# A change to a kernel

A Trainium2 kernel in raw Bass. Each change is traced through the code before it is run; then its result is given, and at the end why.

## The inputs

From the reference program:

~~~python
kernel_name = 'mk_prb_d1_jaxref_r8_dc11f1'
_drawn_inputs = setup_inputs
def setup_inputs(seed: int=0):
    np.random.seed(seed)
    _w = jnp.asarray
    def _L0_attn_setup():
        import jax, jax.numpy as jnp
        import numpy as np
        D_MODEL = 128
        SCALE = float(np.sqrt(D_MODEL))
        key = jax.random.key(seed)
        k1, k2, k3 = jax.random.split(key, 3)
        input_data = jax.random.normal(k1, (4, 256, D_MODEL), dtype=jnp.float32)
        qk = jax.random.normal(k2, (D_MODEL, D_MODEL), dtype=jnp.float32) / SCALE
        ov = jax.random.normal(k3, (D_MODEL, D_MODEL), dtype=jnp.float32) / SCALE
        return {'input_data': input_data, 'qk': qk, 'ov': ov}
    _L0_attn_in = _L0_attn_setup()
    def _L0_ffn_setup():
        import jax, jax.numpy as jnp
        import numpy as np
        B, S, D, F, E = (8, 128, 128, 512, 8)
        EPS = 1e-05
        key = jax.random.key(seed)
        ks = jax.random.split(key, 4)
        s = 0.02
        return {'input_features': jax.random.normal(ks[0], (B, S, D), jnp.float32), 'centroids': jax.random.normal(ks[1], (E, D), jnp.float32) * 0.1, 'ln_g': jnp.ones((E, D), jnp.float32), 'ln_b': jnp.zeros((E, D), jnp.float32), 'w1': jax.random.normal(ks[2], (E, D, F), jnp.float32) * s, 'b1': jnp.zeros((E, F), jnp.float32), 'w2': jax.random.normal(ks[3], (E, F, D), jnp.float32) * s, 'b2': jnp.zeros((E, D), jnp.float32)}
    _L0_ffn_in = _L0_ffn_setup()
    _d = {'L0_attn_input_data': _L0_attn_in['input_data'], 'L0_attn_qk': _L0_attn_in['qk'], 'L0_attn_ov': _L0_attn_in['ov'], 'L0_ffn_centroids': _L0_ffn_in['centroids'], 'L0_ffn_ln_g': _L0_ffn_in['ln_g'], 'L0_ffn_ln_b': _L0_ffn_in['ln_b'], 'L0_ffn_w1': _L0_ffn_in['w1'], 'L0_ffn_b1': _L0_ffn_in['b1'], 'L0_ffn_w2': _L0_ffn_in['w2'], 'L0_ffn_b2': _L0_ffn_in['b2']}
    _x0 = _d['L0_attn_input_data']
    _d['L0_attn_input_data'] = jax.random.normal(jax.random.fold_in(jax.random.key(seed), 1), (2, 2048, 128), dtype=_x0.dtype)
    del _x0
    return _d
def setup_inputs(seed=0):
    import zlib
    import numpy as np
    out = dict(_drawn_inputs(seed))
    spreads = {'L0_ffn_ln_g': (1.0, 0.6),
     'L0_ffn_ln_b': (0.0, 2.0),
     'L0_ffn_b1': (0.0, 0.635),
     'L0_ffn_b2': (0.0, 0.1)}
    factors = {}
    for name, (base, spread) in spreads.items():
        noise = np.random.default_rng([zlib.crc32(name.encode()), seed]).standard_normal(out[name].shape)
        drawn = base * np.exp(spread * noise) if base else spread * noise
        out[name] = jnp.asarray(drawn.astype(out[name].dtype))
    for name, factor in factors.items():
        out[name] = (out[name] * factor).astype(out[name].dtype)
    return out
~~~

## The kernel

This version passes the check below. Parts that the changes do not touch are left out, as marked.

~~~python
import concourse.bass as bass
from concourse import mybir
from contextlib import ExitStack
F32 = mybir.dt.float32
F16 = mybir.dt.float16
BF16 = mybir.dt.bfloat16
I32 = mybir.dt.int32
U32 = mybir.dt.uint32
ALU = mybir.AluOpType
ACT = mybir.ActivationFunctionType
AX = mybir.AxisListType
P = 128
EPS = 1e-5
W_SCALE = 16.0
QK_SCALE = 64.0
SHIFT = 32.0
MASK = -1e30
LAST = P - 1
def flat(ap):
    return ap.rearrange("p a b -> p (a b)")
def build(nc, x, qk, ov, cent, ln_g, ln_b, w1, b1, w2, b2, sorted_x, sorted_y, out):
    B, S, D = x.shape
    E, _, F = w1.shape
    assert D == P
    N = B * S
    NT = N // P
    GT = 4
    GW = GT * P
    NG = N // GW
    NQ = 4
    BG = S // GW
    BT = S // P
    FC = F // P
    FT = 2
    FW = FT * P
    NS = NT // FT + E
    UNITS = [GT * (g + 1) for g in range(BG)]
    STEPS = sum(UNITS)
    SCALE = float(D) ** -0.5
    x_t = x.rearrange("b (t p) d -> p (b t) d", p=P)
    out_t = out.rearrange("b (t p) d -> p (b t) d", p=P)
    with ExitStack() as ctx:
        def sb(name, shape, dt=F32):
            return ctx.enter_context(nc.sbuf_tensor(name, shape, dt))
        def sem(name):
            return ctx.enter_context(nc.semaphore(name))
        x_sb = sb("x_sb", [P, NT, P])
        xn = sb("xn", [P, NT, P])
        yg = xn
        xa_hi = sb("xa_hi", [P, NT, P], F16)
        xa_lo = sb("xa_lo", [P, NT, P], F16)
        x2 = sb("x2", [P, NT, 2 * P], F16)
# ... lines 53 to 58 left out
        b1_sb = sb("b1_sb", [2 * E, F])
        b1_hi = sb("b1_hi", [2 * E, F], F16)
        b1_hl = sb("b1_hl", [2 * E, F], F16)
        pick_b1 = sb("pick_b1", [2 * E, E, P], F16)
        pick_wide = sb("pick_wide", [2 * E, E, P], F16)
        x2_f = sb("x2_f", [P, 2, GT, P])
        w1_hl = sb("w1_hl", [P, E, 2 * F], F16)
        w2_hl = sb("w2_hl", [P, E, 2 * F], F16)
        b2_sb = sb("b2_sb", [2, E * P])
        b2_hi = sb("b2_hi", [2, E * P], F16)
        b2_lo = sb("b2_lo", [2, E * P])
        b2_hl = sb("b2_hl", [2, E * P], F16)
        small = sb("small", [3 * 8, P])
        smallT = sb("smallT", [P, 3 * 8])
        cent_hi = sb("cent_hi", [P, E], F16)
# ... lines 74 to 83 left out
        CT = sb("CT", [P, P])
# ... lines 85 to 106 left out
        base = sb("base", [P, E])
# ... lines 108 to 113 left out
        tile_e = sb("tile_e", [1, NS + 4], I32)
# ... lines 115 to 117 left out
        neg_max = sb("neg_max", [P, GT, P], F16)
# ... lines 119 to 125 left out
        h_hi = sb("h_hi", [P, 2, FC * FW], F16)
        h_lo = sb("h_lo", [P, 2, FC * FW], F16)
        y_sb = sb("y_sb", [P, 2, FT * P])
        row16 = sb("row16", [2, P], F16)
        psum = ctx.enter_context(nc.psum_tensor("psum", [P, 8, 512], F32))
        bank = [psum[:, i, :] for i in range(8)]
        s_xin = [sem(f"s_xin{i}") for i in range(NQ)]
# ... lines 133 to 148 left out
        s_basep = sem("s_basep")
        s_x2hi = sem("s_x2hi")
        s_xahi = sem("s_xahi")
        s_xalo = sem("s_xalo")
        s_kp = sem("s_kp")
        s_khi = sem("s_khi")
        s_klo = sem("s_klo")
# ... lines 156 to 162 left out
        s_Ae = sem("s_Ae")
        s_w1p = sem("s_w1p")
        s_w1hi = sem("s_w1hi")
# ... lines 166 to 197 left out
        s_out = sem("s_out")
        s_yal = sem("s_yal")
        s_halves = sem("s_halves")
        s_b2hi = sem("s_b2hi")
        s_b1hi = sem("s_b1hi")
        s_b1 = sem("s_b1")
        s_choose = sem("s_choose")
        s_sort = sem("s_sort")
        s_blocks = sem("s_blocks")
        s_base = sem("s_base")
        s_cntc = sem("s_cntc")
        s_b2 = sem("s_b2")
        s_dve_roots = sem("s_dve_roots")
        s_x2lo = sem("s_x2lo")
        s_Aw = sem("s_Aw")
        s_amax = sem("s_amax")
        def tile(t, i, n=P):
            return flat(t[:, bass.ds(i, 1), :])
        def most(t, g):
            return t[:, bass.ds(g * GT, GT), 0:LAST]
        xn_g, hi_g, lo_g, x_g = (t[:].rearrange("p (g t) d -> p g (t d)", t=GT) for t in (xn, xa_hi, xa_lo, x_sb))
        w1_flat, w2_flat = (flat(t[:]) for t in (w1_hl, w2_hl))
        hidden_ps = [psum[:, 2 * u:2 * u + 2, :].rearrange("p a b -> p (a b)") for u in range(2)]
        def cols(t, i, n=GW):
            return t[:, bass.ds(i * n, n)]
        def wait(eng, s, n):
            if not isinstance(n, int) or n > 0:
                eng.wait_ge(s, n)
        LAGS = 4
        class Tick:
            def __init__(self, reg, n):
                self.reg, self.n = reg, n
            def __add__(self, k):
                return Tick(self.reg, self.n + k)
            def __sub__(self, k):
                return Tick(self.reg, self.n - k)
        def of(t):
            return t.n if isinstance(t.reg, int) else t.reg + t.n
        def par(t):
            return t.n % 2
        def is_in(t):
            return not isinstance(t.reg, int) or 0 <= t.n < NG
        def ticks(eng, tick):
            for n in range(LAGS):
                tick(Tick(0, n))
            with eng.Fori(LAGS // 2, NG // 2) as r:
                for u in range(2):
                    tick(Tick(r * 2, u))
            for n in range(NG, NG + LAGS + 1):
                tick(Tick(0, n))
        DIAG_UNITS = ((0, 1), (2, 3, 4), (5, 6, 7), ())
        wide = [P, NT, E]
        def linked(eng, s):
            steps = [0]
            def link(ins):
                steps[0] += 1
                ins.then_inc(s, 1)
                eng.wait_ge(s, steps[0])
            return link
        def choose_experts(eng):
            link = linked(eng, s_choose)
            eng.wait_ge(s_affp, NG)
            link(eng.tensor_copy(flat(aff[:]), bank[7][:, 0:NT * E]))
            eng.tensor_reduce(amax[:], aff[:], AX.X, ALU.max).then_inc(s_amax, 1)
            eng.wait_ge(s_amax, 1)
            link(eng.tensor_tensor(hit[:], aff[:], amax[:, :].unsqueeze(2).broadcast_to(wide), ALU.is_equal))
            link(eng.tensor_tensor(hit[:], hit[:], rank_w[:, :].unsqueeze(1).broadcast_to(wide), ALU.mult))
            link(eng.tensor_reduce(posf[:], hit[:], AX.X, ALU.max))
            link(eng.tensor_tensor(onehot[:], hit[:], posf[:, :].unsqueeze(2).broadcast_to(wide), ALU.is_equal))
            eng.tensor_copy(onehot16[:], onehot[:]).then_inc(s_onehot, 1)
        def block_experts(eng):
            eng.wait_ge(s_base, 1)
            link = linked(eng, s_blocks)
            link(eng.tensor_tensor(slot_hit[:], slot[:], base[0:1, :].unsqueeze(1).broadcast_to([1, NS, E]), ALU.is_ge))
            link(eng.tensor_reduce(tile_ef[:], slot_hit[:], AX.X, ALU.add))
            eng.tensor_scalar(tile_e[:, 0:NS], tile_ef[:], -1.0, None, ALU.add).then_inc(s_tile_e, 1)
# ... lines 274 to 304 left out
        def _(sp):
            for g in range(NG):
                sp.dma_start(x_sb[:, g * GT:(g + 1) * GT, :], x_t[:, g * GT:(g + 1) * GT, :]).then_inc(s_xin[g * NQ // NG], 16)
            for dst, src in ((b1_sb[0:E, :], b1), (b1_sb[E:2 * E, :], b1),
                             (b2_sb[0:1, :], b2.rearrange("(o e) f -> o (e f)", o=1)),
                             (b2_sb[1:2, :], b2.rearrange("(o e) f -> o (e f)", o=1))):
                sp.dma_start(dst, src).then_inc(s_bias, 16)
            for e in range(E):
                wait(sp, s_w1p, e - 1)
                sp.dma_start(w1_raw[:, e % 2, :], w1[e, :, :]).then_inc(s_wl[0][e % 2], 16)
                for f in range(2 * e, min(2 * e + 2, E)):
# ... lines 316 to 324 left out
            def block_of(t, k):
                return (t[bass.ds(k, 1), :, :, :]).rearrange("k p t d -> p (k t) d")
            def load_sorted(k, u):
                sp.dma_start(xs_sb[:, u, :, :], block_of(src, k)).then_inc(s_xs[u], 16)
            def store_sorted(k, u):
                sp.wait_ge(s_ysb, k + 1)
                sp.dma_start(block_of(dst, k), y_sb[:, u, :].rearrange("p (t d) -> p t d", d=P)).then_inc(s_yst[u], 16)
            def move(k, u):
                if not isinstance(k, int) or k < NS:
                    wait(sp, s_tr, k - 1)
                    load_sorted(k, u)
                if not isinstance(k, int) or k >= 4:
                    store_sorted(k - 4, u)
# ... lines 338 to 352 left out
        def _(pool):
# ... lines 354 to 363 left out
            pool.affine_select(out=CT[:], in_=CT[:], compare_op=ALU.is_gt, fill=0.0, base=LAST,
                               pattern=[[-1, P]], channel_multiplier=0).then_inc(s_core, 1)
            for dst, value in ((xa_hi[:, :, LAST:P], 1.0), (xa_lo[:, :, LAST:P], 0.0), (x2[:, :, LAST:P], 1.0),
                               (x2[:, :, 2 * P - 1:2 * P], 0.0), (neg_max[:], 0.0), (row16[:], W_SCALE),
                               (pick_wide[:], 0.0), (tile_e[:], 0)):
                pool.memset(dst, value).then_inc(s_const, 1)
            pool.iota(rank_w[:], pattern=[[-1, E]], base=E, channel_multiplier=0,
                      allow_small_or_imprecise_dtypes=True).then_inc(s_const, 1)
            pool.iota(slot[:], pattern=[[1, NS], [0, E]], base=0, channel_multiplier=0,
                      allow_small_or_imprecise_dtypes=True).then_inc(s_const, 1)
            pool.affine_select(out=ident16[:], in_=onesf[:], compare_op=ALU.is_equal, fill=0.0, base=0,
                               pattern=row, channel_multiplier=-1).then_inc(s_const, 1)
# ... lines 376 to 381 left out
                               pattern=[[-1, P]], channel_multiplier=1).then_inc(s_const, 1)
            pool.affine_select(out=mask_kq[:], in_=zero[:, 0:P], compare_op=ALU.is_ge, fill=MASK, base=0,
                               pattern=row, channel_multiplier=-1).then_inc(s_const, 1)
            n = 15
            pool.wait_ge(s_const, n)
            for k, first_row in enumerate((0, -E)):
                pool.affine_select(out=pick_wide[:], in_=pick_wide[:], compare_op=ALU.not_equal, fill=1.0 / W_SCALE,
                                   base=first_row, pattern=[[-1, E], [0, P]], channel_multiplier=1).then_inc(s_const, 1)
                pool.wait_ge(s_const, n + 1 + k)
            pool.affine_select(out=pick_b1[:], in_=pick_wide[:], compare_op=ALU.is_ge, fill=0.0, base=-LAST,
                               pattern=[[0, E], [1, P]], channel_multiplier=0).then_inc(s_const, 1)
            def tick(t):
                if is_in(t):
                    pool.wait_ge(s_xa, of(t) + 1)
                    u = par(t)
                    if is_in(t - 2):
                        wait(pool, s_x2lo, of(t) - 1)
                    r2 = rs[:, 1, bass.ds(of(t) * GT, GT)].unsqueeze(2).broadcast_to([P, GT, P])
                    pool.tensor_tensor(out=x2_f[:, u, :, :],
                                       in0=xn[:, bass.ds(of(t) * GT, GT), :], in1=r2, op=ALU.mult).then_inc(s_x2f, 1)
                if is_in(t - 1):
                    g = of(t - 1)
                    pool.wait_ge(s_xahi, g + 1)
                    pool.tensor_tensor(out=most(xa_lo, g), in0=most(xn, g), in1=most(xa_hi, g),
                                       op=ALU.subtract).then_inc(s_xalo, 1)
                    pool.wait_ge(s_x2hi, g + 1)
                    to = x2[:, bass.ds(g * GT, GT), :]
                    pool.tensor_tensor(out=to[:, :, P:2 * P - 1], in0=x2_f[:, 1 - par(t), :, 0:LAST],
                                       in1=to[:, :, 0:LAST], op=ALU.subtract).then_inc(s_x2lo, 1)
                if isinstance(t.reg, int) and t.n < E // 2:
                    for e in range(2 * t.n, 2 * t.n + 2):
                        pool.wait_ge(s_w2hi, e + 1)
                        pool.tensor_tensor(out=w2_hl[:, e, F:2 * F], in0=w2_raw[:, e % 2, :], in1=w2_hl[:, e, 0:F],
                                           op=ALU.subtract).then_inc(s_w2lo, 1)
            ticks(pool, tick)
            def base(b):
                with pool.Fori(b * BG, (b + 1) * BG) as g:
                    pool.tensor_tensor(out=tile(x_g, g, GW), in0=tile(x_g, g, GW), in1=tile(xn_g, g, GW),
                                       op=ALU.add).then_inc(s_basep, 1)
# ... lines 421 to 437 left out
            with pool.Fori(0, NG - 1) as g:
                y = yg[:, bass.ds(g * GT, GT), :]
                pool.tensor_tensor(out=y, in0=y, in1=alpha[:, bass.ds(g * GT, GT)].unsqueeze(2).broadcast_to([P, GT, P]),
                                   op=ALU.mult).then_inc(s_yal, 1)
                pool.wait_ge(s_yal, g + 1)
                pool.wait_ge(s_att, g * 2 + 2)
                pool.tensor_tensor(out=tile(x_g, g, GW), in0=tile(x_g, g, GW), in1=tile(yg_g, g, GW),
                                   op=ALU.add).then_inc(s_sum, 1)
        N_CONST = 18
        N_SMALL = 5
        H = NT // NQ
        @block.vector
        def _(v):
            chain = [0]
            def link(ins):
                chain[0] += 1
                ins.then_inc(s_dve, 1)
                v.wait_ge(s_dve, chain[0])
            def statistics(h):
                v.wait_ge(s_xin[h], 16 * NG // NQ)
                for t in range(h * H, (h + 1) * H):
                    v.bn_stats(stats[:, t, :], x_sb[:, t, :]).then_inc(s_bn, 1)
                v.wait_ge(s_bn, (h + 1) * H)
                for t in range(h * H, (h + 1) * H):
                    v.bn_aggr(mv[:, t, :], stats[:, t, :]).then_inc(s_ag, 1)
                v.wait_ge(s_ag, (h + 1) * H)
            def variances(h):
                a = slice(h * H, (h + 1) * H)
                var = mv[:, a, 1:2].rearrange("p a b -> p (a b)")
                link(v.tensor_scalar(vs[:, 0, 0, a], var, EPS, None, ALU.add))
                link(v.reciprocal(nw[:, 0, 0, a], vs[:, 0, 0, a]))
                link(v.tensor_tensor(nw[:, 0, 1, a], nw[:, 0, 0, a], var, ALU.mult))
                v.tensor_scalar(vs[:, 0, 1, a], nw[:, 0, 1, a], EPS, None, ALU.add).then_inc(s_dve_roots, 1)
            def inverse_roots(h):
                a = slice(h * H, (h + 1) * H)
                v.wait_ge(s_actc, h + 1)
                v.wait_ge(s_dve_roots, h + 1)
                link(v.reciprocal(rs[:, :, a], vs[:, 1, :, a]))
                link(v.tensor_tensor(nw[:, 0, :, a], rs[:, :, a], rs[:, :, a], ALU.mult))
                link(v.tensor_tensor(nw[:, 1, :, a], nw[:, 0, :, a], vs[:, 0, :, a], ALU.mult))
                link(v.tensor_scalar(nw[:, 0, :, a], nw[:, 1, :, a], -0.5, 1.5, ALU.mult, ALU.add))
                link(v.tensor_tensor(rs[:, :, a], rs[:, :, a], nw[:, 0, :, a], ALU.mult))
# ... lines 480 to 485 left out
            v.tensor_copy(ovC[:, 0:P], bank[2][:, 0:P]).then_inc(s_smallc, 1)
            v.tensor_copy(ovC[:, P:P + 1], ident[:, LAST:P]).then_inc(s_smallc, 1)
            inverse_roots(0)
            v.wait_ge(s_const, N_CONST)
            def folded():
                v.wait_ge(s_small, 2)
                v.tensor_scalar(G_hi[:], bank[3][:, 0:P], QK_SCALE, None, ALU.mult).then_inc(s_halves, 1)
                v.tensor_scalar(cent_hi[:], bank[4][:, 0:E], QK_SCALE, None, ALU.mult).then_inc(s_halves, 1)
                v.wait_ge(s_halves, 2)
                v.scalar_tensor_tensor(out=G_lo[:], in0=bank[3][:, 0:P], scalar=QK_SCALE, in1=G_hi[:],
                                       op0=ALU.mult, op1=ALU.subtract).then_inc(s_smallc, 1)
                v.scalar_tensor_tensor(out=cent_lo[:], in0=bank[4][:, 0:E], scalar=QK_SCALE, in1=cent_hi[:],
                                       op0=ALU.mult, op1=ALU.subtract).then_inc(s_smallc, 1)
            def b1_halves():
                v.wait_ge(s_b1hi, 1)
                link(v.scalar_tensor_tensor(out=b1_hl[:], in0=b1_sb[:], scalar=W_SCALE, in1=b1_hi[:],
                                            op0=ALU.mult, op1=ALU.subtract))
                v.tensor_copy(b1_hl[0:E, :], b1_hi[0:E, :]).then_inc(s_b1, 1)
            def tick(t):
                if is_in(t):
                    g, grp = of(t), [P, GT, P]
                    on = bass.ds(g * GT, GT)
                    to = xn[:, on, :]
                    if isinstance(g, int):
                        for i in range(g * GT, (g + 1) * GT):
                            ins = v.tensor_scalar(xn[:, i, :], x_sb[:, i, :], mv[:, i, 0:1], rs[:, 0, i:i + 1],
                                                  ALU.subtract, ALU.mult)
                        ins.then_inc(s_xa, 1)
                    else:
                        v.tensor_tensor(to, x_sb[:, on, :], mv[:, on, 0:1].broadcast_to(grp), ALU.subtract).then_inc(s_centred, 1)
                        v.wait_ge(s_centred, g - (LAGS - 1))
                        v.tensor_tensor(to, to, rs[:, 0, on].unsqueeze(2).broadcast_to(grp), ALU.mult).then_inc(s_xa, 1)
                if is_in(t - 2):
                    g = of(t - 2)
                    v.wait_ge(s_w1hi, g + 1)
                    v.scalar_tensor_tensor(out=tile(w1_hl, g)[:, F:2 * F], in0=bank[5 + par(t)][:], scalar=W_SCALE,
                                           in1=tile(w1_hl, g)[:, 0:F], op0=ALU.mult, op1=ALU.subtract).then_inc(s_w1lo, 1)
                if is_in(t):
                    g = of(t)
                    A = A_e[:, par(t), :]
                    v.tensor_scalar(A, CT[:], smallT[:, bass.ds(g + E, 1)], None, ALU.mult).then_inc(s_Aw, 1)
                    v.wait_ge(s_Aw, g + 1)
                    v.tensor_copy(A[:, LAST:P], smallT[:, bass.ds(g + 2 * E, 1)]).then_inc(s_Ae, 1)
                if is_in(t - 4):
                    g = of(t - 4)
                    v.wait_ge(s_qhi, g + 1)
                    v.scalar_tensor_tensor(out=cols(qT_lo, g), in0=bank[2 + par(t)][:], scalar=1.0 / QK_SCALE,
                                           in1=cols(qT_hi, g), op0=ALU.mult, op1=ALU.subtract).then_inc(s_qlo, 1)
                if isinstance(t.reg, int) and t.n == 0:
                    folded()
                    b1_halves()
                if isinstance(t.reg, int) and t.n < NQ:
                    if t.n:
                        inverse_roots(t.n)
                    if t.n + 1 < NQ:
                        statistics(t.n + 1)
                        variances(t.n + 1)
            ticks(v, tick)
            v.wait_ge(s_b2hi, 1)
            link(v.scalar_tensor_tensor(out=b2_lo[:], in0=b2_sb[:], scalar=W_SCALE, in1=b2_hi[:],
                                        op0=ALU.mult, op1=ALU.subtract))
            link(v.tensor_copy(b2_hl[:], b2_lo[:]))
            v.tensor_copy(b2_hl[0:1, :], b2_hi[0:1, :]).then_inc(s_b2, 1)
            def reduce_unit(n, where, i, c, width):
                v.wait_ge(s_max_mm, n + 1)
                v.tensor_reduce(row_max[:, i, c:c + 1] if isinstance(c, int) else row_max[:, i, bass.ds(c, 1)],
                                bank[where][:, 0:width], AX.X, ALU.max).then_inc(s_max, 1)
            def row_maxima(b, g, units_done):
                v.wait_ge(s_max, units_done)
                if g:
                    link(v.tensor_reduce(row_m[:], row_max[:, :, 0:g + 1], AX.X, ALU.max))
                    m = row_m[:]
                else:
                    m = row_max[:, :, 0]
                v.tensor_scalar(neg_max[:, :, LAST], m, -1.0, SHIFT, ALU.mult, ALU.add).then_inc(s_neg, 1)
            def shift(b, g, where=5):
                v.wait_ge(s_negT, b * BG + g + 1)
                q = qT_hi[96:P, (b * BG + g) * GW:(b * BG + g + 1) * GW]
                v.tensor_tensor(q, q, bank[where][96:P, :], ALU.add).then_inc(s_shift, 1)
            def weights_low(n, par, off):
                v.wait_ge(s_exp, n + 1)
                wait(v, s_pvlo, n - 1)
                v.tensor_tensor(p_lo[:, par, off:GW], p_sb[:, par, off:GW], p_hi[:, par, off:GW],
                                ALU.subtract).then_inc(s_plo, 1)
# ... lines 570 to 582 left out
            def first_maxima():
                for i in range(GT):
                    reduce_unit(i, 2 + i % 2, i, 0, (i + 1) * P)
                row_maxima(0, 0, GT)
                choose_experts(v)
                shift(0, 0)
            def turned(k, u):
                v.wait_ge(s_tr, k + 1)
                v.tensor_copy(x2T[:, u, :], bank[6][:].bitcast(F16)[:, 0:2 * FW]).then_inc(s_x2T, 1)
            def sigmoids():
                v.wait_ge(s_actc, NQ + 1)
                link(v.tensor_scalar(eneg[:], eneg[:], 1.0, None, ALU.add))
                link(v.reciprocal(alpha[:], eneg[:]))
# ... lines 596 to 600 left out
                    def unit(k):
                        i, c = k % GT, g + k // GT
                        reduce_unit(u0 + g * GT + k, 2 + i % 2, i, c, GW if c == g else (i + 1) * P)
                    def chunk(c, first=False):
                        for i in range(GT):
                            if more:
                                reduce_unit(c * GT + (u0 + i), 2 + i % 2, i, c, GW)
                            weights_low(c * GT + (n0 + i), i % 2, 0)
                            if first and i == 0:
                                quotients(b, g - 1)
                                if b == 0 and g == BG - 1:
                                    block_experts(v)
                                    sigmoids()
# ... lines 614 to 636 left out
                def lows(k, u):
                    v.wait_ge(s_hhi, k + 1)
                    v.scalar_tensor_tensor(out=h_lo[:, u, :], in0=hidden_ps[u], scalar=0.0, in1=h_hi[:, u, :],
                                           op0=ALU.max, op1=ALU.subtract).then_inc(s_hlo, 1)
                def block(m, u, before=(), between=()):
                    static = isinstance(m, int)
                    for f in before:
                        f()
                    if not (static and m + 3 >= NS):
                        turned(m + 3, 1 - u)
                    for f in between:
                        f()
                    if not (static and m + 2 >= NS):
                        lows(m + 2, u)
# ... lines 651 to 667 left out
            def last_group():
                v.wait_ge(s_gath, 16 * NT)
                v.wait_ge(s_att, 2 * NG)
                for i in range((NG - 1) * GT, NT):
                    ins = v.scalar_tensor_tensor(out=x_sb[:, i, :], in0=yg[:, i, :], scalar=alpha[:, i:i + 1],
                                                 in1=x_sb[:, i, :], op0=ALU.mult, op1=ALU.add)
                ins.then_inc(s_sum_last, 1)
# ... lines 675 to 680 left out
        def _(a):
# ... lines 682 to 684 left out
            def roots(h):
                t = slice(h * H, (h + 1) * H)
                a.wait_ge(s_dve_roots, h + 1)
                a.activation(vs[:, 1, :, t], vs[:, 0, :, t], ACT.Sqrt).then_inc(s_actc, 1)
            roots(0)
            a.wait_ge(s_bias, 16 * 4)
            a.activation(b1_hi[:], b1_sb[:], ACT.Copy, scale=W_SCALE).then_inc(s_b1hi, 1)
            def tick(t):
                if is_in(t):
                    g = of(t)
                    a.wait_ge(s_xa, g + 1)
                    a.activation(most(xa_hi, g), most(xn, g), ACT.Copy).then_inc(s_xahi, 1)
                if is_in(t - 2):
                    g = of(t - 2)
                    a.wait_ge(s_kp, g + 1)
                    for half, to, s in ((0, kT_hi, s_khi), (1, kT_lo, s_klo)):
                        a.activation(cols(to, g), bank[par(t)][:].bitcast(F16)[:, half * GW:(half + 1) * GW],
                                     ACT.Copy).then_inc(s, 1)
                if is_in(t - 1):
                    g = of(t - 1)
                    a.wait_ge(s_w1p, g + 1)
                    a.activation(tile(w1_hl, g)[:, 0:F], bank[5 + par(t - 1)][:], ACT.Copy, scale=W_SCALE).then_inc(s_w1hi, 1)
                    a.wait_ge(s_x2f, g + 1)
                    a.activation(x2[:, bass.ds(g * GT, GT), 0:LAST], x2_f[:, par(t - 1), :, 0:LAST], ACT.Copy).then_inc(s_x2hi, 1)
                if is_in(t - 3):
                    g = of(t - 3)
                    a.wait_ge(s_qp, g + 1)
                    a.activation(cols(qT_hi, g), bank[2 + par(t - 3)][:], ACT.Copy, scale=1.0 / QK_SCALE).then_inc(s_qhi, 1)
                if isinstance(t.reg, int) and t.n < E // 2:
                    for e in range(2 * t.n, 2 * t.n + 2):
                        u = e % 2
                        a.wait_ge(s_wl[1][u], (e - u) * 8 + 16)
                        a.activation(w2_raw[:, u, :], w2_raw[:, u, :], ACT.Copy, scale=W_SCALE).then_inc(s_w2s, 1)
                        a.wait_ge(s_w2s, e + 1)
                        a.activation(w2_hl[:, e, 0:F], w2_raw[:, u, :], ACT.Copy).then_inc(s_w2hi, 1)
                if isinstance(t.reg, int) and t.n + 1 < NQ:
                    roots(t.n + 1)
            ticks(a, tick)
            a.activation(b2_hi[:], b2_sb[:], ACT.Copy, scale=W_SCALE).then_inc(s_b2hi, 1)
            def counts():
                a.wait_ge(s_cnt, 1)
                a.activation(flat(cum[:, 0, :, :]), bank[5][:, NT * E:2 * NT * E], ACT.Copy).then_inc(s_cntc, 1)
                a.activation(flat(below[:]), bank[5][:, 0:NT * E], ACT.Copy).then_inc(s_cntc, 1)
            def exp_step(n, par, off):
                a.wait_ge(s_sc, n + 1)
                wait(a, s_pv, n - 1)
                wait(a, s_plo, n - 1)
                a.activation(p_hi[:, par, off:GW], bank[par][:, off:GW], ACT.Exp, scale=SCALE).then_inc(s_phi, 1)
                a.activation(p_sb[:, par, off:GW], bank[par][:, off:GW], ACT.Exp, scale=SCALE).then_inc(s_exp, 1)
            def features(b, g, steps):
                a.wait_ge(s_pvlo, steps)
                if b * BG + g:
                    a.wait_ge(s_fin, 2 * (b * BG + g))
                a.activation(oT[:], bank[4][:], ACT.Copy).then_inc(s_oT, 1)
# ... lines 739 to 761 left out
                def highs(k, u):
                    a.wait_ge(s_z, k + 1)
                    a.activation(h_hi[:, u, :], hidden_ps[u], ACT.Relu).then_inc(s_hhi, 1)
                def rows(k, u):
                    a.wait_ge(s_y, k + 1)
                    if not isinstance(k, int) or k >= 2:
                        a.wait_ge(s_yst[u], (k - u) * 8)
                    a.activation(y_sb[:, u, :], bank[4 + u][:, 0:FT * P], ACT.Copy,
                                 scale=1.0 / (W_SCALE * W_SCALE)).then_inc(s_ysb, 1)
# ... lines 771 to 785 left out
        def _(pe):
# ... lines 787 to 797 left out
            def tick(t):
                if is_in(t - 3):
                    g = of(t - 3)
                    pe.wait_ge(s_klo, g + 1)
                    if is_in(t - 5):
                        pe.wait_ge(s_qlo, g - 1)
                    q = bank[2 + par(t - 3)][:]
                    mm(q, G_hi[:], cols(kT_hi, g), start=True, stop=False)
                    mm(q, G_hi[:], cols(kT_lo, g), start=False, stop=False)
                    mm(q, G_lo[:], cols(kT_hi, g), start=False, stop=True).then_inc(s_qp, 1)
                    for i in range(GT):
                        hi, lo = (k[:, bass.ds(g * GW + i * P, P)] for k in (kT_hi, kT_lo))
                        to = bank[7][:, bass.ds(g * (GT * E) + i * E, E)]
                        mm(to, hi, cent_hi[:], start=True, stop=False)
                        mm(to, hi, cent_lo[:], start=False, stop=False)
                        m = mm(to, lo, cent_hi[:], start=False, stop=True)
                    m.then_inc(s_affp, 1)
                if is_in(t - 2):
                    g = of(t - 2)
                    pe.wait_ge(s_xalo, g + 1)
                    for half, x16 in enumerate((xa_hi, xa_lo)):
                        for i in range(GT):
                            c = half * GW + i * P
                            m = pe.transpose(bank[par(t)][:].bitcast(F16)[:, c:c + P], tile(x16, g * GT + i), ident16[:])
                    m.then_inc(s_kp, 1)
                if is_in(t):
                    g, u = of(t), par(t)
                    pe.wait_ge(s_Ae, g + 1)
                    pe.wait_ge(s_b1, 1)
                    pe.wait_ge(s_wl[0][u], (g - u) * 8 + 16)
                    if is_in(t - 2):
                        pe.wait_ge(s_w1lo, g - 1)
                    mm(bank[5 + u][:], A_e[:, u, :], w1_raw[:, u, :], start=True, stop=False)
                    mm(bank[5 + u][:], tile(pick_b1, g), b1_hl[:], start=False, stop=True).then_inc(s_w1p, 1)
            ticks(pe, tick)
            pe.wait_ge(s_w1lo, E)
            pe.wait_ge(s_qlo, NG)
            def counts():
                pe.wait_ge(s_onehot, 1)
                oh = flat(onehot16[:])
                mm(bank[5][:, 0:NT * E], upper[:], oh, start=True, stop=True)
                mm(bank[5][:, NT * E:2 * NT * E], ones16[:], oh, start=True, stop=True).then_inc(s_cnt, 1)
            def max_unit(n, b, g, where, i, c, width, ring=2):
                wait(pe, s_max, n + 1 - ring)
                q = (b * BG + g) * GW + i * P
                diag = width is not None
                w = width or GW
                m = mm(bank[where][:, 0:w], qT_hi[:, q:q + P], kT_hi[:, bass.ds(c * GW + b * S, w)], start=True,
                       stop=not diag)
                if diag:
                    m = mm(bank[where][:, w - P:w], ident16[:], mask_qk[:], start=False, stop=True)
                m.then_inc(s_max_mm, 1)
            def shift(b, g, where=5):
                nth = b * BG + g
                if nth == 2:
                    pe.wait_ge(s_cntc, 2)
                pe.wait_ge(s_neg, nth + 1)
                for i in range(GT):
                    t = mm(bank[where][:, i * P:(i + 1) * P], neg_max[:, i, :], ident16[:], start=True, stop=True)
                t.then_inc(s_negT, 1)
# ... lines 858 to 869 left out
            def rows(t, b, j):
                return tile(t, j + b * BT)
            def weighted(n, b, g, par, j, off):
                first = isinstance(j, int) and j == 0
                if first:
                    wait(pe, s_oT, b * BG + g)
                pe.wait_ge(s_phi, n + 1)
                to, w = bank[4][:, off:GW], p_hi[:, par, off:GW]
                mm(to, rows(xa_hi, b, j), w, start=first, stop=False, skip_group_check=True)
                mm(to, rows(xa_lo, b, j), w, start=False, stop=False, skip_group_check=True).then_inc(s_pv, 1)
            def weighted_low(n, b, g, par, j, off):
                pe.wait_ge(s_plo, n + 1)
                last = isinstance(j, int) and j == g * GT + GT - 1
                mm(bank[4][:, off:GW], rows(xa_hi, b, j), p_lo[:, par, off:GW], start=False, stop=last,
                   skip_group_check=True).then_inc(s_pvlo, 1)
# ... lines 885 to 897 left out
            def first_maxima():
                for i in range(GT):
                    max_unit(i, 0, 0, 2 + i % 2, i, 0, (i + 1) * P)
                shift(0, 0)
            def turn(k, u):
                wait(pe, s_x2T, k)
                pe.wait_ge(s_xs[u], (k - u) * 8 + 16)
                for half in range(2):
                    for t in range(FT):
                        m = pe.transpose(bank[6][:].bitcast(F16)[:, half * FW + t * P:half * FW + (t + 1) * P],
                                         xs_sb[:, u, t, half * P:(half + 1) * P], ident16[:])
                m.then_inc(s_tr, 1)
# ... lines 910 to 914 left out
                    def unit(k):
                        i, c = k % GT, g + k // GT
                        max_unit(u0 + g * GT + k, b, g + 1, 2 + i % 2, i, c, None if c == g else (i + 1) * P)
# ... lines 918 to 965 left out
            def ffn():
                def hidden(k, u, e):
                    pe.wait_ge(s_x2T, k + 1)
                    wait(pe, s_hlo, k - 1)
                    for c in range(FC):
                        dst = hidden_ps[u][:, c * FW:(c + 1) * FW]
                        hi = w1_flat[:, bass.ds(e * (2 * F) + c * P, P)]
                        lo = w1_flat[:, bass.ds(e * (2 * F) + (F + c * P), P)]
                        mm(dst, hi, x2T[:, u, 0:FW], start=True, stop=False)
                        mm(dst, hi, x2T[:, u, FW:2 * FW], start=False, stop=False)
                        m = mm(dst, lo, x2T[:, u, 0:FW], start=False, stop=True)
                    m.then_inc(s_z, 1)
                def output(k, u, e):
                    wait(pe, s_ysb, k - 1)
                    pe.wait_ge(s_hlo, k + 1)
                    to = [bank[4 + u][:, t * P:(t + 1) * P] for t in range(FT)]
                    for t in range(FT):
                        mm(to[t], row16[:], b2_hl[:, bass.ds(e * P, P)], start=(t == 0), stop=False, skip_group_check=True)
                    for c in range(FC):
                        hi = w2_flat[:, bass.ds(e * (2 * F) + c * P, P)]
                        lo = w2_flat[:, bass.ds(e * (2 * F) + (F + c * P), P)]
# ... lines 987 to 992 left out
                def experts(k, n=4):
                    _, values = nc.values_load_multi_w_load_instructions(
                        tile_e[0:1, bass.ds(k, n)], engines=[mybir.EngineType.PE], min_val=0, max_val=E - 1,
                        skip_runtime_bounds_check_because="a count of at most E experts, less one")
                    return values
# ... lines 998 to 1017 left out
                hidden(1, 1, e[1])
                pe.wait_ge(s_att, 2 * BG)
                turn(2, 0)
                pe.wait_ge(s_b2, 1)
                n, k = STEPS, 0
                for g in range(BG):
                    def unit(n, i, c, width=None):
                        return lambda: max_unit(n + i, 1, g, 7, i, c, width, ring=1)
                    if g:
# ... lines 1027 to 1054 left out
_INS = ['L0_attn_input_data', 'L0_attn_qk', 'L0_attn_ov', 'L0_ffn_centroids', 'L0_ffn_ln_g', 'L0_ffn_ln_b',
        'L0_ffn_w1', 'L0_ffn_b1', 'L0_ffn_w2', 'L0_ffn_b2']
def kernel(**inputs):
# ... lines 1058 to 1063 left out
    for name in _INS:
        a = _np.ascontiguousarray(inputs[name])
        arrays[f"in_{name}"] = a
        args.append(nc.dram_tensor(f"in_{name}", a.shape, _mybir.dt.from_np(a.dtype), kind="ExternalInput").ap())
    B, S, D = inputs['L0_attn_input_data'].shape
    E = inputs['L0_ffn_w1'].shape[0]
    rows = B * S + E * 256
    args.append(nc.dram_tensor("sorted_x", (rows, 2 * D), _mybir.dt.float16, kind="Internal").ap())
    args.append(nc.dram_tensor("sorted_y", (rows, D), _mybir.dt.float32, kind="Internal").ap())
    args.append(nc.dram_tensor("out", (B, S, D), _mybir.dt.float32, kind="ExternalOutput").ap())
# ... lines 1074 to 1077 left out
~~~

## The check

Each version is built for the chip and then run in the instruction-level simulator with its race detector on. The run must end, and the outputs must be finite and agree with the reference within bounds. A version can fail by a data race, a semaphore race, a deadlock, NaN or inf, wrong values, a read of memory that it has not written, or a refusal by the build. The simulator fills memory that was never written with NaN and refuses most reads of bytes that still belong to an earlier tile.

## Change 1, to the kernel above

~~~diff
--- before.py
+++ after.py
@@ -59,15 +59,14 @@
         b1_sb = sb("b1_sb", [2 * E, F])
         b1_hi = sb("b1_hi", [2 * E, F], F16)
         b1_hl = sb("b1_hl", [2 * E, F], F16)
-        pick_b1 = sb("pick_b1", [2 * E, E, P], F16)
-        pick_wide = sb("pick_wide", [2 * E, E, P], F16)
+        pick = sb("pick", [2 * E, E, P], F16)
+        pick_last = sb("pick_last", [2 * E, E, P], F16)
         x2_f = sb("x2_f", [P, 2, GT, P])
         w1_hl = sb("w1_hl", [P, E, 2 * F], F16)
         w2_hl = sb("w2_hl", [P, E, 2 * F], F16)
-        b2_sb = sb("b2_sb", [2, E * P])
-        b2_hi = sb("b2_hi", [2, E * P], F16)
-        b2_lo = sb("b2_lo", [2, E * P])
-        b2_hl = sb("b2_hl", [2, E * P], F16)
+        b2_sb = sb("b2_sb", [2 * E, P])
+        b2_hi = sb("b2_hi", [2 * E, P], F16)
+        b2_hl = sb("b2_hl", [2 * E, P], F16)
         small = sb("small", [3 * 8, P])
         smallT = sb("smallT", [P, 3 * 8])
         cent_hi = sb("cent_hi", [P, E], F16)
@@ -126,7 +125,6 @@
         h_hi = sb("h_hi", [P, 2, FC * FW], F16)
         h_lo = sb("h_lo", [P, 2, FC * FW], F16)
         y_sb = sb("y_sb", [P, 2, FT * P])
-        row16 = sb("row16", [2, P], F16)
         psum = ctx.enter_context(nc.psum_tensor("psum", [P, 8, 512], F32))
         bank = [psum[:, i, :] for i in range(8)]
         s_xin = [sem(f"s_xin{i}") for i in range(NQ)]
@@ -149,7 +147,7 @@
         s_basep = sem("s_basep")
         s_x2hi = sem("s_x2hi")
         s_xahi = sem("s_xahi")
-        s_xalo = sem("s_xalo")
+        s_xalo = [sem(f"s_xalo{i}") for i in range(2)]
         s_kp = sem("s_kp")
         s_khi = sem("s_khi")
         s_klo = sem("s_klo")
@@ -198,15 +196,13 @@
         s_out = sem("s_out")
         s_yal = sem("s_yal")
         s_halves = sem("s_halves")
-        s_b2hi = sem("s_b2hi")
-        s_b1hi = sem("s_b1hi")
-        s_b1 = sem("s_b1")
+        s_bias_hi = sem("s_bias_hi")
+        s_bias_hl = sem("s_bias_hl")
         s_choose = sem("s_choose")
         s_sort = sem("s_sort")
         s_blocks = sem("s_blocks")
         s_base = sem("s_base")
         s_cntc = sem("s_cntc")
-        s_b2 = sem("s_b2")
         s_dve_roots = sem("s_dve_roots")
         s_x2lo = sem("s_x2lo")
         s_Aw = sem("s_Aw")
@@ -237,6 +233,9 @@
             return t.n % 2
         def is_in(t):
             return not isinstance(t.reg, int) or 0 <= t.n < NG
+        LATE = 2
+        def late(t):
+            return isinstance(t.reg, int) and t.n >= NG - LATE
         def ticks(eng, tick):
             for n in range(LAGS):
                 tick(Tick(0, n))
@@ -306,8 +305,7 @@
             for g in range(NG):
                 sp.dma_start(x_sb[:, g * GT:(g + 1) * GT, :], x_t[:, g * GT:(g + 1) * GT, :]).then_inc(s_xin[g * NQ // NG], 16)
             for dst, src in ((b1_sb[0:E, :], b1), (b1_sb[E:2 * E, :], b1),
-                             (b2_sb[0:1, :], b2.rearrange("(o e) f -> o (e f)", o=1)),
-                             (b2_sb[1:2, :], b2.rearrange("(o e) f -> o (e f)", o=1))):
+                             (b2_sb[0:E, :], b2), (b2_sb[E:2 * E, :], b2)):
                 sp.dma_start(dst, src).then_inc(s_bias, 16)
             for e in range(E):
                 wait(sp, s_w1p, e - 1)
@@ -364,8 +362,8 @@
             pool.affine_select(out=CT[:], in_=CT[:], compare_op=ALU.is_gt, fill=0.0, base=LAST,
                                pattern=[[-1, P]], channel_multiplier=0).then_inc(s_core, 1)
             for dst, value in ((xa_hi[:, :, LAST:P], 1.0), (xa_lo[:, :, LAST:P], 0.0), (x2[:, :, LAST:P], 1.0),
-                               (x2[:, :, 2 * P - 1:2 * P], 0.0), (neg_max[:], 0.0), (row16[:], W_SCALE),
-                               (pick_wide[:], 0.0), (tile_e[:], 0)):
+                               (x2[:, :, 2 * P - 1:2 * P], 0.0), (neg_max[:], 0.0),
+                               (pick[:], 0.0), (tile_e[:], 0)):
                 pool.memset(dst, value).then_inc(s_const, 1)
             pool.iota(rank_w[:], pattern=[[-1, E]], base=E, channel_multiplier=0,
                       allow_small_or_imprecise_dtypes=True).then_inc(s_const, 1)
@@ -382,15 +380,20 @@
                                pattern=[[-1, P]], channel_multiplier=1).then_inc(s_const, 1)
             pool.affine_select(out=mask_kq[:], in_=zero[:, 0:P], compare_op=ALU.is_ge, fill=MASK, base=0,
                                pattern=row, channel_multiplier=-1).then_inc(s_const, 1)
-            n = 15
+            n = 14
             pool.wait_ge(s_const, n)
             for k, first_row in enumerate((0, -E)):
-                pool.affine_select(out=pick_wide[:], in_=pick_wide[:], compare_op=ALU.not_equal, fill=1.0 / W_SCALE,
+                pool.affine_select(out=pick[:], in_=pick[:], compare_op=ALU.not_equal, fill=W_SCALE,
                                    base=first_row, pattern=[[-1, E], [0, P]], channel_multiplier=1).then_inc(s_const, 1)
                 pool.wait_ge(s_const, n + 1 + k)
-            pool.affine_select(out=pick_b1[:], in_=pick_wide[:], compare_op=ALU.is_ge, fill=0.0, base=-LAST,
+            pool.affine_select(out=pick_last[:], in_=pick[:], compare_op=ALU.is_ge, fill=0.0, base=-LAST,
                                pattern=[[0, E], [1, P]], channel_multiplier=0).then_inc(s_const, 1)
             def tick(t):
+                if is_in(t - 1) and not late(t - 1):
+                    g = of(t - 1)
+                    pool.wait_ge(s_xahi, g + 1)
+                    pool.tensor_tensor(out=most(xa_lo, g), in0=most(xn, g), in1=most(xa_hi, g),
+                                       op=ALU.subtract).then_inc(s_xalo[0], 1)
                 if is_in(t):
                     pool.wait_ge(s_xa, of(t) + 1)
                     u = par(t)
@@ -401,9 +404,6 @@
                                        in0=xn[:, bass.ds(of(t) * GT, GT), :], in1=r2, op=ALU.mult).then_inc(s_x2f, 1)
                 if is_in(t - 1):
                     g = of(t - 1)
-                    pool.wait_ge(s_xahi, g + 1)
-                    pool.tensor_tensor(out=most(xa_lo, g), in0=most(xn, g), in1=most(xa_hi, g),
-                                       op=ALU.subtract).then_inc(s_xalo, 1)
                     pool.wait_ge(s_x2hi, g + 1)
                     to = x2[:, bass.ds(g * GT, GT), :]
                     pool.tensor_tensor(out=to[:, :, P:2 * P - 1], in0=x2_f[:, 1 - par(t), :, 0:LAST],
@@ -443,7 +443,7 @@
                 pool.wait_ge(s_att, g * 2 + 2)
                 pool.tensor_tensor(out=tile(x_g, g, GW), in0=tile(x_g, g, GW), in1=tile(yg_g, g, GW),
                                    op=ALU.add).then_inc(s_sum, 1)
-        N_CONST = 18
+        N_CONST = 17
         N_SMALL = 5
         H = NT // NQ
         @block.vector
@@ -496,11 +496,12 @@
                                        op0=ALU.mult, op1=ALU.subtract).then_inc(s_smallc, 1)
                 v.scalar_tensor_tensor(out=cent_lo[:], in0=bank[4][:, 0:E], scalar=QK_SCALE, in1=cent_hi[:],
                                        op0=ALU.mult, op1=ALU.subtract).then_inc(s_smallc, 1)
-            def b1_halves():
-                v.wait_ge(s_b1hi, 1)
-                link(v.scalar_tensor_tensor(out=b1_hl[:], in0=b1_sb[:], scalar=W_SCALE, in1=b1_hi[:],
-                                            op0=ALU.mult, op1=ALU.subtract))
-                v.tensor_copy(b1_hl[0:E, :], b1_hi[0:E, :]).then_inc(s_b1, 1)
+            def bias_halves():
+                v.wait_ge(s_bias_hi, 2)
+                for raw, hi, hl in ((b1_sb, b1_hi, b1_hl), (b2_sb, b2_hi, b2_hl)):
+                    link(v.scalar_tensor_tensor(out=hl[:], in0=raw[:], scalar=W_SCALE, in1=hi[:],
+                                                op0=ALU.mult, op1=ALU.subtract))
+                    v.tensor_copy(hl[0:E, :], hi[0:E, :]).then_inc(s_bias_hl, 1)
             def tick(t):
                 if is_in(t):
                     g, grp = of(t), [P, GT, P]
@@ -515,17 +516,23 @@
                         v.tensor_tensor(to, x_sb[:, on, :], mv[:, on, 0:1].broadcast_to(grp), ALU.subtract).then_inc(s_centred, 1)
                         v.wait_ge(s_centred, g - (LAGS - 1))
                         v.tensor_tensor(to, to, rs[:, 0, on].unsqueeze(2).broadcast_to(grp), ALU.mult).then_inc(s_xa, 1)
+                if is_in(t - 1) and late(t - 1):
+                    g = of(t - 1)
+                    v.wait_ge(s_xahi, g + 1)
+                    v.tensor_tensor(most(xa_lo, g), most(xn, g), most(xa_hi, g), ALU.subtract).then_inc(s_xalo[1], 1)
                 if is_in(t - 2):
                     g = of(t - 2)
                     v.wait_ge(s_w1hi, g + 1)
-                    v.scalar_tensor_tensor(out=tile(w1_hl, g)[:, F:2 * F], in0=bank[5 + par(t)][:], scalar=W_SCALE,
+                    v.scalar_tensor_tensor(out=tile(w1_hl, g)[:, F:2 * F], in0=bank[5 + par(t)][:], scalar=1.0 / W_SCALE,
                                            in1=tile(w1_hl, g)[:, 0:F], op0=ALU.mult, op1=ALU.subtract).then_inc(s_w1lo, 1)
                 if is_in(t):
                     g = of(t)
                     A = A_e[:, par(t), :]
-                    v.tensor_scalar(A, CT[:], smallT[:, bass.ds(g + E, 1)], None, ALU.mult).then_inc(s_Aw, 1)
+                    v.tensor_scalar(A, CT[:], smallT[:, bass.ds(g + E, 1)], W_SCALE * W_SCALE, ALU.mult,
+                                    ALU.mult).then_inc(s_Aw, 1)
                     v.wait_ge(s_Aw, g + 1)
-                    v.tensor_copy(A[:, LAST:P], smallT[:, bass.ds(g + 2 * E, 1)]).then_inc(s_Ae, 1)
+                    v.tensor_scalar(A[:, LAST:P], smallT[:, bass.ds(g + 2 * E, 1)], W_SCALE * W_SCALE, None,
+                                    ALU.mult).then_inc(s_Ae, 1)
                 if is_in(t - 4):
                     g = of(t - 4)
                     v.wait_ge(s_qhi, g + 1)
@@ -533,7 +540,7 @@
                                            in1=cols(qT_hi, g), op0=ALU.mult, op1=ALU.subtract).then_inc(s_qlo, 1)
                 if isinstance(t.reg, int) and t.n == 0:
                     folded()
-                    b1_halves()
+                    bias_halves()
                 if isinstance(t.reg, int) and t.n < NQ:
                     if t.n:
                         inverse_roots(t.n)
@@ -541,11 +548,6 @@
                         statistics(t.n + 1)
                         variances(t.n + 1)
             ticks(v, tick)
-            v.wait_ge(s_b2hi, 1)
-            link(v.scalar_tensor_tensor(out=b2_lo[:], in0=b2_sb[:], scalar=W_SCALE, in1=b2_hi[:],
-                                        op0=ALU.mult, op1=ALU.subtract))
-            link(v.tensor_copy(b2_hl[:], b2_lo[:]))
-            v.tensor_copy(b2_hl[0:1, :], b2_hi[0:1, :]).then_inc(s_b2, 1)
             def reduce_unit(n, where, i, c, width):
                 v.wait_ge(s_max_mm, n + 1)
                 v.tensor_reduce(row_max[:, i, c:c + 1] if isinstance(c, int) else row_max[:, i, bass.ds(c, 1)],
@@ -688,7 +690,8 @@
                 a.activation(vs[:, 1, :, t], vs[:, 0, :, t], ACT.Sqrt).then_inc(s_actc, 1)
             roots(0)
             a.wait_ge(s_bias, 16 * 4)
-            a.activation(b1_hi[:], b1_sb[:], ACT.Copy, scale=W_SCALE).then_inc(s_b1hi, 1)
+            a.activation(b1_hi[:], b1_sb[:], ACT.Copy, scale=W_SCALE).then_inc(s_bias_hi, 1)
+            a.activation(b2_hi[:], b2_sb[:], ACT.Copy, scale=W_SCALE).then_inc(s_bias_hi, 1)
             def tick(t):
                 if is_in(t):
                     g = of(t)
@@ -703,7 +706,7 @@
                 if is_in(t - 1):
                     g = of(t - 1)
                     a.wait_ge(s_w1p, g + 1)
-                    a.activation(tile(w1_hl, g)[:, 0:F], bank[5 + par(t - 1)][:], ACT.Copy, scale=W_SCALE).then_inc(s_w1hi, 1)
+                    a.activation(tile(w1_hl, g)[:, 0:F], bank[5 + par(t - 1)][:], ACT.Copy, scale=1.0 / W_SCALE).then_inc(s_w1hi, 1)
                     a.wait_ge(s_x2f, g + 1)
                     a.activation(x2[:, bass.ds(g * GT, GT), 0:LAST], x2_f[:, par(t - 1), :, 0:LAST], ACT.Copy).then_inc(s_x2hi, 1)
                 if is_in(t - 3):
@@ -720,7 +723,6 @@
                 if isinstance(t.reg, int) and t.n + 1 < NQ:
                     roots(t.n + 1)
             ticks(a, tick)
-            a.activation(b2_hi[:], b2_sb[:], ACT.Copy, scale=W_SCALE).then_inc(s_b2hi, 1)
             def counts():
                 a.wait_ge(s_cnt, 1)
                 a.activation(flat(cum[:, 0, :, :]), bank[5][:, NT * E:2 * NT * E], ACT.Copy).then_inc(s_cntc, 1)
@@ -814,7 +816,10 @@
                     m.then_inc(s_affp, 1)
                 if is_in(t - 2):
                     g = of(t - 2)
-                    pe.wait_ge(s_xalo, g + 1)
+                    if late(t - 2):
+                        pe.wait_ge(s_xalo[1], g + 1 - (NG - LATE))
+                    else:
+                        pe.wait_ge(s_xalo[0], g + 1)
                     for half, x16 in enumerate((xa_hi, xa_lo)):
                         for i in range(GT):
                             c = half * GW + i * P
@@ -823,12 +828,12 @@
                 if is_in(t):
                     g, u = of(t), par(t)
                     pe.wait_ge(s_Ae, g + 1)
-                    pe.wait_ge(s_b1, 1)
+                    pe.wait_ge(s_bias_hl, 2)
                     pe.wait_ge(s_wl[0][u], (g - u) * 8 + 16)
                     if is_in(t - 2):
                         pe.wait_ge(s_w1lo, g - 1)
                     mm(bank[5 + u][:], A_e[:, u, :], w1_raw[:, u, :], start=True, stop=False)
-                    mm(bank[5 + u][:], tile(pick_b1, g), b1_hl[:], start=False, stop=True).then_inc(s_w1p, 1)
+                    mm(bank[5 + u][:], tile(pick_last, g), b1_hl[:], start=False, stop=True).then_inc(s_w1p, 1)
             ticks(pe, tick)
             pe.wait_ge(s_w1lo, E)
             pe.wait_ge(s_qlo, NG)
@@ -979,8 +984,9 @@
                     wait(pe, s_ysb, k - 1)
                     pe.wait_ge(s_hlo, k + 1)
                     to = [bank[4 + u][:, t * P:(t + 1) * P] for t in range(FT)]
+                    biases = pick[:].rearrange("k e d -> k (e d)")[:, bass.ds(e * P, P)]
                     for t in range(FT):
-                        mm(to[t], row16[:], b2_hl[:, bass.ds(e * P, P)], start=(t == 0), stop=False, skip_group_check=True)
+                        mm(to[t], biases, b2_hl[:], start=(t == 0), stop=False, skip_group_check=True)
                     for c in range(FC):
                         hi = w2_flat[:, bass.ds(e * (2 * F) + c * P, P)]
                         lo = w2_flat[:, bass.ds(e * (2 * F) + (F + c * P), P)]
@@ -1018,7 +1024,6 @@
                 hidden(1, 1, e[1])
                 pe.wait_ge(s_att, 2 * BG)
                 turn(2, 0)
-                pe.wait_ge(s_b2, 1)
                 n, k = STEPS, 0
                 for g in range(BG):
                     def unit(n, i, c, width=None):
~~~

### Trace

1. The diff, in order.
 - SBUF: `pick_b1`/`pick_wide` become `pick_last`/`pick`; `b2_sb`, `b2_hi`, `b2_hl` become 2E rows by P; `b2_lo` and `row16` go.
 - Semaphores: `s_xalo` becomes a pair; `s_b2hi`, `s_b1hi`, `s_b1`, `s_b2` give way to `s_bias_hi`, `s_bias_hl`.
 - New helper `late(t)` with `LATE = 2`.
 - SP: b2 is loaded twice as [E, P].
 - Pool: one memset fewer, `n = 14`, fill `W_SCALE`; the `xa_lo` subtraction moves to the head of the tick and runs only if not late.
 - `N_CONST` 18 to 17.
 - DVE: `bias_halves`, a late `xa_lo` branch, `A_e` times 256, `w1` low half with 1/16; the b2 block after the ticks goes.
 - ACT: both bias highs before the ticks, `w1` high half with 1/16.
 - PE: new `s_xalo` waits, `s_bias_hl` wait, `pick_last` operand, `pick` by `b2_hl` in `output`; the `s_b2` wait goes.

2. Bias buffers. `b2_sb[0:E, :]` and `b2_sb[E:2 * E, :]` fill all 16 rows, and ACT waits `s_bias` at 64, all four DMAs. It writes `b1_hi` and `b2_hi`, one `s_bias_hi` each; DVE waits for 2. For each bias, `link(...)` writes all of `hl` and waits on `s_dve`, and then `tensor_copy(hl[0:E, :], hi[0:E, :])` overwrites the top half and increments `s_bias_hl`. PE waits for 2 in every tick, so the later read of `b2_hl` is ordered without `s_b2`. The removed waits take their increments with them.

3. Constants. The printed memset list falls from 8 to 7, so 15 becomes 14. Two `affine_select` calls bring 16, `pick_last` 17, which equals `N_CONST`. DVE waits for 17 before its ticks and PE waits on `s_Ae` after that, so `pick` and `pick_last` are written before PE uses them.

4. Scale. `A_e` carries 256, so the `w1` product in banks 5 and 6 is 256 times the folded weight. The bias term is 16 (`pick_last`) times 16·b1, also 256·b1. ACT's 1/16 leaves 16 times the weight, as before, and DVE's 1/16 with the subtraction leaves the matching low half. Formerly, the matmul was unscaled (1/16 by 16·b1) and the scale was 16: the same result. For b2, the product was 16 times 16·b2 through `row16`; now it is `pick`'s 16 in rows e and e+E times `b2_hl`'s high and low parts. `biases` is [16, 128], `b2_hl` is [16, 128], and `to[t]` is [128, 128]: the shapes agree and both operands are F16. The orientation (token or feature) is unchanged in effect: `pick` is constant along its columns, as `row16` was.

5. Is `late` right for every tick? NG = 8 and LAGS = 4. `ticks` makes static ticks 0 to 3, then `Fori(2, 4)` with u = 0, 1, that is ticks 4 to 7 with a register, and then static ticks 8 to 12. `late(t)` needs `isinstance(t.reg, int)`, so it is false in all of ticks 4 to 7 whatever their value.

6. Producers of `xa_lo`, by hand. Pool's condition is `is_in(t - 1) and not late(t - 1)`. Static ticks 1, 2, 3 give g = 0, 1, 2. Loop ticks 4, 5, 6, 7 give g = 3, 4, 5, 6, since a register tick is never late. Static tick 8 has t-1 = 7, late, so Pool skips it. Pool therefore raises `s_xalo[0]` to 7. DVE's condition is `is_in(t - 1) and late(t - 1)`: false in the loop, true at tick 8 for g = 7, out of range at tick 9. DVE raises `s_xalo[1]` to 1 only. Group 6, which `LATE = 2` names as late, is written by Pool under `s_xalo[0]`.

7. Consumer. PE uses t-2. Static ticks 2 and 3 take g = 0, 1; loop ticks take g = 2 to 5 and wait `s_xalo[0]` at 3 to 6. Static tick 8 has t-2 = 6, which is late: the wait is `pe.wait_ge(s_xalo[1], g + 1 - (NG - LATE))`, that is 1. Tick 9 has g = 7 and waits for 2.

8. Tick 8 on PE: the wait for 1 is met by DVE's group 7, yet the transposes read `tile(x16, 24 + i)` of `xa_lo`, tiles 24 to 27, which Pool wrote. Does something else order Pool's write before this read?
 - DVE's group 7 subtraction waits `s_xahi` at 8, raised by ACT at the head of tick 7, before ACT's wait for `s_x2f` at 7 there.
 - ACT's earlier tick 6 waited `s_x2f` at 6, raised by Pool in tick 5.
 - Even `s_x2f` at 7 is raised in Pool tick 6; Pool's group 6 subtraction heads tick 7, after both.
 - PE's other tick 8 wait, `s_klo` at 6, comes from ACT tick 7 after `s_kp` at 6, and that rests on `s_xalo[0]` at 6: group 5.
 - `s_qlo` at 4, and the earlier `s_w1lo` and `s_Ae`, come from DVE, which in the printed ticks waits on no Pool semaphore of tick 7.
 No chain covers Pool's seventh `s_xalo[0]` increment. The architecture page of the Trainium skill says engines run independently and are ordered only through semaphores, so the write and the read of `xa_lo` tiles 24 to 27 are unordered.

9. Tick 9 on PE: `s_xalo[1]` must reach 2 and its only producer gives 1. If execution got there, PE would stop for good, before `s_kp` at 8. This hang is certain too, but one tick after the unordered read.

10. Remaining places. Pool's moved subtraction at tick t waits `s_xahi` at t, raised by ACT in tick t-1 on `s_xa` alone; no cycle. DVE's `tensor_scalar` with a [P, 1] scalar and an immediate is an ordinary form, as `tensor_scalar(xn...)` and the `-0.5, 1.5` call already use. DVE and Pool write disjoint groups of `xa_lo`, 7 against 0 to 6. Space shrinks or stays near. Part of `output` is left out; the finding does not rest on it.

11. Weighing. There are two faults with one cause: the loop's group 6 is produced by Pool but awaited as DVE's. PE first meets the unordered read of group 6 in tick 8, which the race detector should flag whatever the real timing, as no semaphore chain joins the accesses. The starved wait follows in tick 9. Forecast: a data race on `xa_lo`, with a hang as the alternative if the detector does not stop the run first.

Verdict before the run: it fails with a data race (chance of passing: 2 in 100).

### Result

The version failed with a data race.

~~~text
RaceCondition: Single-core race (core 0)
READ(xa_lo) without proper synchronization with prior op WRITE(xa_lo) which is Pool instruction #55, but this READ is only synchronized with Pool instructions through #52.
Prior Instruction I-307 :  PL TensorTensor out=[dt.float16@xa_lo_set:R[Pool_tmp_312][[4096, 128], [128, 4], [1, 127]]] in=[dt.float32@xn_set:R[Pool_tmp_284][[4096, 128], [128, 4], [1, 127]], dt.float16@xa_hi_set:R[Pool_tmp_310][[4096, 128], [128, 4], [1, 127]]] op=AluOpType.subtract  update:S[s_xalo0]++1
Current Instruction I-2891 :  PE Matmult out=[dt.float16@psum_set+512:[[8192, 128], [1, 128]]] in=[dt.float16@ident16_set:[[128, 128], [1, 128]], dt.float16@xa_lo_set+3072:[[4096, 128], [1, 128]]] start_tensor_calc=True stop_tensor_calc=True is_transpose=True tile_size=(128, 128) tile_position=(0, 0) 
~~~

## Trying a fix

Steps 6 to 8 found it: `xa_lo_set+3072` is tile 24, group 6. Pool #55 is its tick 7 subtraction; #52, three instructions earlier, is group 5's. `LATE = 2` sends PE to `s_xalo[1]`, while register ticks leave DVE only group 7.

~~~diff
--- before.py
+++ after.py
@@ -234,5 +234,5 @@
         def is_in(t):
             return not isinstance(t.reg, int) or 0 <= t.n < NG
-        LATE = 2
+        LATE = 1
         def late(t):
             return isinstance(t.reg, int) and t.n >= NG - LATE
~~~

With `LATE = 1`, Pool still writes groups 0 to 6 and DVE group 7. PE at tick 8 waits for `s_xalo[0]` at 7, and at tick 9 for `s_xalo[1]` at 1, so the starved wait of step 9 goes too. No count or space total changes. What remains is a fault hidden behind this stop, in the bias or scale changes or in left-out lines; the printed counts and arithmetic agree, so that risk is small. Chance of passing: 93 in 100.

The patched version passed the check.

The run confirms that with `LATE = 1` group 6 is awaited where Pool signals it and group 7 where DVE does. The patch cures the fault and adds no surplus order; the patched version was not run on a chip. It gives up a setting of two late groups, though DVE made only group 7 before as well. Running ticks 4 to 7 outside the `Fori` as static ticks would be another place to mend (not run).

## Why change 1 failed

The rule that decides the case comes from the architecture page of the Trainium skill: engines are ordered only through semaphores. Before the change one `s_xalo`, awaited at g + 1, protected the read.

A chip would be harmed: PE may read unfinished bytes, and the code's tick 9 wait for 2 has only one increment, a hang (not run).

The trace in hindsight. The forecast was right, by the real cause. Steps 5 to 8 decided it and hold. The passing run bears them out.

Step 10 is false in "raised by ACT in tick t-1 on `s_xa` alone". That activation also stands behind ACT's tick t-2 waits, `s_kp` at t-3 and `s_x2f` at t-2. Those rest on Pool work of tick t-3, so its "no cycle" still holds. Step 10 is also false in that the two calls it cites "already use" a [P, 1] scalar with an immediate: `tensor_scalar(xn...)` takes two [P, 1] scalars and the `-0.5, 1.5` call two immediates. The mixed form is still sound, since the patched version keeps it and passes. Step 2's "in every tick" is too wide: PE's `s_bias_hl` wait stands under `is_in(t)`, so only in ticks 0 to 7, which is still before `output`.

Step 9's count is sound, but its hang was not run, because the race came first. No finding rested on left-out lines.

To carry over. When a pipelined loop hands its last groups to another engine under a second semaphore, list for each group which tick form, static or register, the producer and the consumer meet it in. A test that holds only for static ticks must select the same groups on both sides, despite their different lags.
